# A change to a kernel

A Trainium2 kernel in raw Bass. Each change is traced through the code before it is run; then its result is given, and at the end why.

## The inputs

The reference program's inputs, by name, type and shape:

~~~text
L0_attn_x: float32 [16, 512, 128]
L0_attn_ln1_g: float32 [128]
L0_attn_ln1_b: float32 [128]
L0_attn_WQ: float32 [128, 128]
L0_attn_bQ: float32 [128]
L0_attn_WK: float32 [128, 128]
L0_attn_bK: float32 [128]
L0_attn_WV: float32 [128, 128]
L0_attn_bV: float32 [128]
L0_attn_WO: float32 [128, 128]
L0_attn_bO: float32 [128]
L0_attn_Wg: float32 [128, 128]
L0_attn_bg: float32 [128]
L0_attn_A: float32 [64]
L0_attn_Bw: float32 [128, 64]
L0_attn_Cw: float32 [64, 128]
L0_attn_ln2_g: float32 [128]
L0_attn_ln2_b: float32 [128]
L0_attn_W1: float32 [128, 512]
L0_attn_b1: float32 [512]
L0_attn_W2: float32 [512, 128]
L0_attn_b2: float32 [128]
L0_ffn_norm_weight: float32 [128]
L0_ffn_gate_weight: bfloat16 [8, 128]
L0_ffn_gate_bias: bfloat16 [8]
L0_ffn_mlp1_weight: bfloat16 [8, 256, 128]
L0_ffn_mlp1_bias: bfloat16 [8, 256]
L0_ffn_mlp2_weight: bfloat16 [8, 128, 128]
L0_ffn_mlp2_bias: bfloat16 [8, 128]
~~~

## The kernel

This version passes the check below. Parts that the changes do not touch are left out, as marked.

~~~python
from contextlib import ExitStack
import numpy as np
import concourse.bass as bass
from concourse import mybir
ALU = mybir.AluOpType
ACT = mybir.ActivationFunctionType
AX = mybir.AxisListType
F32 = mybir.dt.float32
BF16 = mybir.dt.bfloat16
B, T, D = 16, 512, 128
P = 128
NT = T // P
H, DH = 16, 8
NPAIR = H // 2
HG = 4
NG = H // HG
NCH = NG * NT
N = 64
DFF = 512
NJ = DFF // P
E, I = 8, 128
VW = 32
NPART = 3
SHIFT = 6 * DH
EPS = 1e-5
LIMIT, ALPHA = 7.0, 1.702
G_LIMIT = float(LIMIT / (1.0 + np.exp(-ALPHA * LIMIT)))
SCALE = float(1.0 / np.sqrt(np.float32(DH)))
NEG = -1e30
TIE = -1e-37
CONSTS = 4
class Signal:
    def __init__(self, sem, per):
        self.sem, self.per = sem, per
def build(nc, a, out):
    with ExitStack() as ctx:
        def sb(name, shape, dt=F32):
            return ctx.enter_context(nc.sbuf_tensor(name, shape, dt))
        def signal(name, per):
            return Signal(ctx.enter_context(nc.semaphore(name)), per)
        ps = ctx.enter_context(nc.psum_tensor("ps", [P, 8, 512], F32))
        def bank(k):
            return ps[:, k, :]
        def bank_t(k):
            return ps[:, k, :].rearrange("p (t d) -> p t d", t=NT)
        def bank_bf2(k):
            return ps[:, k, :].bitcast(BF16)[:, T:]
        def bank_bf(k):
            return ps[:, k, :].bitcast(BF16)[:, 0:T]
# ... lines 50 to 73 left out
        b2st = sb("b2st", [P, P], BF16)
        xl = sb("xl", [P, 2, NT, D])
        stats = sb("stats", [P, NT, 6])
        mv = sb("mv", [P, NT, 2])
# ... lines 78 to 101 left out
        NPT = 4
# ... lines 103 to 149 left out
        ident_set = signal("ident_set", 1)
        masks_set = signal("masks_set", 1)
        weights_in = signal("weights_in", 1)
        experts_in = signal("experts_in", 1)
# ... lines 154 to 156 left out
        consts = signal("consts", 1)
        x_in = signal("x_in", 16)
        xr_in = signal("xr_in", 16)
        xn_copied = signal("xn_copied", 16)
# ... lines 161 to 165 left out
        out_st = signal("out_st", 16)
        stats_ok = signal("stats_ok", 2)
        mv_ok = signal("mv_ok", 1)
        r1_step = signal("r1_step", 2)
        r2_step = signal("r2_step", 4)
        xn_ok = signal("xn_ok", 2)
        xc_ok = signal("xc_ok", 1)
# ... lines 173 to 245 left out
        def apart(eng, b):
            if not isinstance(b, int):
                eng.sem_inc(spare[eng], 1)
        def set_spare(eng, name):
            spare[eng] = ctx.enter_context(nc.semaphore(name))
        def done(signal, batch, count=None):
            value = batch * signal.per + (signal.per if count is None else count)
            if isinstance(value, int) and value <= 0:
                return blank_set.sem, 1
            return signal.sem, value
        x_d = a["x"].rearrange("b (t p) d -> b p t d", p=P)
        o_d = out.rearrange("b (t p) d -> b p t d", p=P)
        def row_of(v):
            return v.rearrange("(o d) -> o d", o=1).broadcast_to([P, v.shape[0]])
        def col_of(v, n=1):
            return v.rearrange("(j p) -> p j", j=n)
        WEIGHTS = [
# ... lines 263 to 266 left out
        LATER_WEIGHTS = [
# ... lines 268 to 275 left out
        EXPERTS = [
# ... lines 277 to 279 left out
        BLANKS = [
# ... lines 281 to 283 left out
        two_ones = float(np.array([0x3F803F80], np.uint32).view(np.float32)[0])
        LATER_BLANKS = [
            (kd[0][:].rearrange("p n t -> p (n t)").bitcast(F32), two_ones), (zrow[:], 0.0), (cp[:], 0.0),
            (qz[0][:], 0.0), (st[:], 0.0),
        ]
        ONES = [(st[N:N + 1], 1.0), *((va[:, i, :, :, DH:DH + 1], 1.0) for i in range(2))]
        ALL_BLANKS = len(BLANKS) + len(LATER_BLANKS)
        N_MASKS = 3 + NPART
        qk_d = nc.dram_tensor("qk_parts", (2, P, 6, T), BF16, kind="Internal").ap()
        nm_d = nc.dram_tensor("minus_maxima", (NPART * H, T), BF16, kind="Internal").ap()
        def at(tensor, b):
            return tensor[b] if isinstance(b, int) else tensor[bass.ds(b, 1)].rearrange("o p t d -> (o p) t d")
        block = ctx.enter_context(nc.Block())
        def schedule(eng, body):
            for b in range(-2, 2):
                body(b, b % 2)
            with eng.Fori(1, B // 2 - 1) as pair:
                body(2 * pair, 0)
                body(2 * pair + 1, 1)
            for b in range(B - 2, B + 1):
                body(b, b % 2)
        def has(b, lo=0):
            return not isinstance(b, int) or lo <= b < B
        def all_set(eng):
            for s, n in ((blank_set, ALL_BLANKS + len(ONES)), (va_set, 1), (ident_set, 2), (weights_in, 16 * len(WEIGHTS)),
                         (later_weights_in, 16 * len(LATER_WEIGHTS)), (consts, CONSTS)):
                eng.wait_ge(s.sem, n)
        def start(b, which):
            return isinstance(b, int) and b == which
        @block.sync
        def _(sp):
            sp.dma_start(xl[:, 0], at(x_d, 0)).then_inc(x_in.sem, 16)
            for dst, src in WEIGHTS:
                sp.dma_start(dst, src).then_inc(weights_in.sem, 16)
            sp.wait_ge(blank_set.sem, len(BLANKS))
            for dst, src in LATER_WEIGHTS:
                sp.dma_start(dst, src, allow_slow_non_contiguous=True).then_inc(later_weights_in.sem, 16)
            def body(b, q):
                if start(b, -2):
                    sp.wait_ge(*done(stats_ok, 0))
                    sp.dma_start(xl[:, 1], at(x_d, 1)).then_inc(x_in.sem, 16)
                elif has(b + 2) and not start(b, -1):
                    sp.wait_ge(*done(xn_ok, b))
                    sp.dma_start(xl[:, q], at(x_d, b + 2)).then_inc(x_in.sem, 16)
                if has(b - 1):
                    sp.wait_ge(*done(ob_ok, b - 1))
                    sp.dma_start(at(o_d, b - 1), ob[:]).then_inc(out_st.sem, 16)
                if has(b):
                    sp.dma_start(xr[:], at(x_d, b)).then_inc(xr_in.sem, 16)
                if start(b, -2):
                    all_set(sp)
                if has(b + 2):
                    sp.wait_ge(*done(stacks_in, b + 1))
                    for n, parts in enumerate((qp, kp)):
                        sp.wait_ge(*done(qklo_ok, b + 2, n + 1))
                        for first, count in ((0, 3), (3, 2), (5, 1)):
                            src = parts[:, 0:count] if n else \
                                parts[:, 3 - count:4 - count].to_broadcast([P, count, T])
                            sp.dma_start(qk_d[n, :, first:first + count], src).then_inc(qk_out.sem, 16)
                    if start(b, -1):
                        sp.wait_ge(stacks_set.sem, 2)
                    sp.wait_ge(*done(sT_ps, b))
                    sp.wait_ge(*done(qk_out, b + 2))
                    for par in range(2):
                        first = 64 * par
                        sp.dma_start(qz[q][first + SHIFT:first + SHIFT + NPART, :, par],
                                     zrow[:].unsqueeze(1).to_broadcast([NPART, NPAIR, T])).then_inc(stacks_in.sem, 16)
                        for n, dst in enumerate((qz[q][first:first + SHIFT, :, par], kd[q][first:first + SHIFT])):
                            src = qk_d[n].rearrange("(p two d) c t -> two (d c) p t", two=2, d=DH)[par]
                            sp.dma_start(dst, src).then_inc(stacks_in.sem, 16)
                if has(b + 1):
                    sp.wait_ge(*done(nmT_ok, b + 1))
                    sp.wait_ge(*done(shift_in, b))
                    sp.dma_start(nm_d, nmT[:]).then_inc(nm_out.sem, 16)
                    sp.wait_ge(*done(nm_out, b + 1))
                    for par in range(2):
                        sp.dma_start(qz[1 - q][64 * par + SHIFT:64 * par + SHIFT + NPART, :, par],
                                     nm_d.rearrange("(r p two) t -> two r p t", r=NPART, two=2)[par]).then_inc(shift_in.sem, 16)
                if has(b + 1):
                    sp.wait_ge(*done(xn_ok, b + 1))
                    sp.wait_ge(*done(x1_ok, b))
                    sp.dma_start(xnr[:], xn[:, 1 - q]).then_inc(xn_copied.sem, 16)
                    sp.wait_ge(*done(xc_ok, b + 1))
                    sp.wait_ge(*done(z_ok, b))
                    sp.dma_start(xcr[:], xc[:, 1 - q]).then_inc(xc_copied.sem, 16)
# ... lines 369 to 371 left out
        def _(pe):
            pe.wait_ge(ident_set.sem, 2)
            pe.wait_ge(experts_in.sem, 16 * len(EXPERTS))
            for k in range(6):
                for c in range(4):
                    if k < 4:
                        src = m1raw[:, 2 * k + c // 2, c % 2, :]
                    else:
                        src = m2raw[:, 4 * (k - 4) + c, :]
                    mm = nc.tensor.transpose(bank_bf(k)[:, P * c:P * (c + 1)], src, identb[:])
                mm.then_inc(expert_ps.sem, 1)
            pe.wait_ge(weights_in.sem, 16 * len(WEIGHTS))
            def score_t(b, q, n):
# ... lines 385 to 388 left out
                if n >= 2:
                    pe.wait_ge(*done(exp_ok, b, n - 1))
                else:
                    pe.wait_ge(*done(hid_ok, b - 1))
                    if isinstance(b, int) and b == 0:
                        for s in (st_ok, qkr_ok, v_ok):
                            pe.wait_ge(*done(s, b + 1))
                w_q = 2 * P if j < NT - 1 else P
                for pr in range(2):
                    p = 2 * g + pr
# ... lines 399 to 402 left out
            def score(b, q, n, pr):
                g, i = n // NT, n % NT
                if n == 0:
                    pe.wait_ge(*done(stacks_in, b))
                    pe.wait_ge(*done(gc_ok, b - 2, E))
                    pe.wait_ge(*done(gpre_ok, b))
                else:
                    pe.wait_ge(*done(mx_ok, b, 2 * n - 1 + pr))
                lo = 0 if i else P
                o = bank(4 + pr).rearrange("p (r k) -> p r k", r=2)
                p = 2 * g + pr
# ... lines 414 to 419 left out
            def values(b, q, n):
                g, j = n // NT, n % NT
                pe.wait_ge(*done(pt_ok, b, n + 1))
                if n == 0:
                    pe.wait_ge(*done(v_ok, b))
                    pe.wait_ge(*done(s_ok, b - 1))
                    if isinstance(b, int) and b == 0:
                        pe.wait_ge(*done(lg_ok, b + 1))
                elif j == 0:
                    pe.wait_ge(*done(ot_ok, b, g))
                w_q = 2 * P if j < NT - 1 else P
                for c in range(HG):
                    mm = nc.tensor.matmul(ps[32 * c:32 * (c + 1), 6, P * j:P * j + w_q], va[:, q, j, HG * g + c, :],
# ... lines 433 to 435 left out
            def turn_out(b, g):
                pe.wait_ge(*done(ot_ok, b, g + 1))
                if g == 0:
                    pe.wait_ge(*done(cb_ok, b - 1))
                else:
                    pe.wait_ge(*done(ao_ok, b, g))
                for t in range(NT):
                    mm = nc.tensor.transpose(bank_t(7)[:, t], ot[:, P * t:P * (t + 1)], ident[:])
                mm.then_inc(ott_ps.sem, 1)
            def turn4(k, src):
                for t in range(NT):
                    mm = nc.tensor.transpose(k[:, P * t:P * (t + 1)], src(t), identb[:] if src(t).dtype == BF16 else ident[:])
                return mm
            def body(b, q):
                main, nxt, nx2 = has(b), has(b + 1), has(b + 2)
                def turn_h0():
                    pe.wait_ge(*done(h0_ok, b + 2))
                    if main:
                        pe.wait_ge(*done(exp_ok, b, NCH))
                    else:
                        for s in (st_ok, qkr_ok, v_ok):
                            pe.wait_ge(*done(s, b + 1))
                    turn4(bank(0), lambda t: h0[:, t]).then_inc(hT_ps.sem, 1)
                def project_qk():
                    pe.wait_ge(*done(hT_ok, b + 2))
                    nc.tensor.matmul(bank(1), wq[:], hT[:], start=True, stop=True).then_inc(q_ps.sem, 1)
                    nc.tensor.matmul(bank(2), wk[:], hT[:], start=True, stop=True).then_inc(k_ps.sem, 1)
                def project_uv():
                    nc.tensor.matmul(bank(0), bw[:], hT[:], start=True, stop=True).then_inc(u_ps.sem, 1)
                    for t in range(NT):
                        mm = nc.tensor.matmul(bank_t(3)[:, t], hT[:, P * t:P * (t + 1)], wv[:], start=True, stop=True)
                    mm.then_inc(v_ps.sem, 1)
                if start(b, -2):
                    pe.wait_ge(expert_sb.sem, 6)
                if nx2 and not main:
                    turn_h0()
                    project_qk()
                    project_uv()
                if start(b, -1):
                    all_set(pe)
                    pe.wait_ge(masks_set.sem, N_MASKS)
                for n in range(NCH + 4):
                    if nxt and n < NCH:
# ... lines 479 to 513 left out
                if nx2:
                    for s in ((nmT_ok, cT_ok) if nxt else ()):
                        pe.wait_ge(*done(s, b + 1))
                    if not main:
                        pe.wait_ge(*done(gpre_ok, b + 1))
                    for t in range(NT):
                        mm = nc.tensor.matmul(bank_t(5)[:, t], hT[:, P * t:P * (t + 1)], wg[:], start=True, stop=True)
                    mm.then_inc(g_ps.sem, 1)
                def up(e):
# ... lines 523 to 526 left out
                    if e == 1:
                        pe.wait_ge(*done(s1_ok, b))
                    elif e >= 2:
                        pe.wait_ge(*done(ga_ok, b, e - 1))
                        pe.wait_ge(*done(gc_ok, b, e - 1))
# ... lines 532 to 534 left out
                def down(e):
                    pe.wait_ge(*done(act_ok, b, e + 1))
                    for t in range(NT):
                        mm = nc.tensor.matmul(bank_t(7)[:, t], act_t[:, e % 3, P * t:P * (t + 1)], m2[:, e], start=False,
                                              stop=e == E - 1, skip_group_check=True)
                    mm.then_inc(down_ps.sem, 1)
                def router():
                    turn4(bank_bf(6), lambda t: nf[:, t]).then_inc(nfT_ps.sem, 1)
                def logits():
                    pe.wait_ge(*done(nfn_ok, b + 2))
                    for t in range(NT):
                        mm = nc.tensor.matmul(bank(6)[:, T // 2 + E * t:T // 2 + E * (t + 1)], nfn[:, P * t:P * (t + 1)], gw[:], start=True, stop=True)
                    mm.then_inc(lg_ps.sem, 1)
                def mlp_up(j):
                    if j == 0:
                        pe.wait_ge(*done(h2T_ok, b))
                    elif j == 1:
                        pe.wait_ge(*done(ga_ok, b, E - 1))
                    elif j == 3:
                        pe.wait_ge(*done(gc_ok, b, E - 1))
                    nc.tensor.matmul(bank((6, 0, 1, 2)[j]), w1[:, P * j:P * (j + 1)], h2T[:], start=True, stop=True).then_inc(w1_ps.sem, 1)
                if main:
# ... lines 557 to 592 left out
                    mm.then_inc(w2_ps.sem, 1)
                elif nx2:
                    pe.wait_ge(later_weights_in.sem, 16 * len(LATER_WEIGHTS))
                    pe.wait_ge(*done(nf_ok, b + 2))
# ... lines 597 to 602 left out
        def _(act):
            for dst, src in EXPERTS:
                act.dma_start(dst, src).then_inc(experts_in.sem, 16)
            for k in range(6):
                act.wait_ge(expert_ps.sem, k + 1)
                dst = m1[:, 2 * k:2 * k + 2].rearrange("p e s i -> p (e s i)") if k < 4 else \
                    m2[:, 4 * (k - 4):4 * (k - 3)].rearrange("p e d -> p (e d)")
                nc.scalar.activation(dst, bank_bf(k), ACT.Copy).then_inc(expert_sb.sem, 1)
            def body(b, q):
                main, nxt, nx2 = has(b), has(b + 1), has(b + 2)
                if has(b - 1):
                    act.wait_ge(*done(z_ok, b - 1))
                    act.wait_ge(*done(w_ok, b - 2))
# ... lines 616 to 622 left out
                def cast_x():
                    act.wait_ge(*done(xn_ok, b + 2))
                    act.wait_ge(*done(xc_copied, b))
                    nc.scalar.activation(xc[:, q], xn[:, q], ACT.Copy).then_inc(xc_ok.sem, 1)
                def norm_h(t):
                    act.wait_ge(*done(r2_step, b + 2))
                    act.wait_ge(*done(hT_ps, b + 1))
                    nc.scalar.activation(h0[:, t], xn[:, q, t], ACT.Copy, scale=r2[:, t:t + 1]).then_inc(h0_ok.sem, 1)
                def hT_in():
                    act.wait_ge(*done(hT_ps, b + 2))
                    act.wait_ge(*done(g_ps, b + 1))
                    nc.scalar.activation(hT[:], bank(0), ACT.Identity, bias=cols["ln1_b"][:], scale=cols["ln1_g"][:]).then_inc(hT_ok.sem, 1)
                def qk_in():
                    act.wait_ge(*done(qk_out, b + 1))
                    for n, (signal_ps, dst, bias) in enumerate(((q_ps, qp, "bQ"), (k_ps, kp, "bK"))):
                        act.wait_ge(*done(signal_ps, b + 2))
                        nc.scalar.activation(dst[:, 0], bank(1 + n), ACT.Identity, bias=cols[bias][:]).then_inc(qkhi_ok.sem, 1)
                if nx2 and not main:
                    cast_x()
                    for t in range(NT):
# ... lines 643 to 649 left out
                for n in range(NCH + 4):
                    if main and n < NCH:
                        act.wait_ge(*done(sT_ps, b, n + 1))
                        if n >= NPT:
                            act.wait_ge(*done(pv_ps, b, n - NPT + 1))
                        else:
                            act.wait_ge(*done(pv_ps, b - 1, NCH - NPT + n + 1))
                        w_q = 2 * P if n % NT < NT - 1 else P
                        src = ps[:, 2 * (n % 2):2 * (n % 2) + 2, :].rearrange("p c (r q) -> p (c r) q", r=2)[:, :, 0:w_q]
                        nc.scalar.activation(pt[:, n % NPT, :, 0:w_q], src, ACT.Exp, scale=SCALE).then_inc(exp_ok.sem, 1)
# ... lines 660 to 684 left out
                def router_in():
                    act.wait_ge(*done(nfT_ps, b + 2))
                    act.wait_ge(*done(nfT_ok, b + 1))
                    act.wait_ge(*done(lg_ps, b + 1))
                    nc.scalar.activation(nfn[:], bank_bf(6), ACT.Copy).then_inc(nfn_ok.sem, 1)
                if main:
# ... lines 691 to 693 left out
                    for e in range(E):
                        act.wait_ge(*done(up_ps, b, e + 1))
                        if e >= 2:
                            act.wait_ge(*done(gc_ok, b, e - 1))
                        else:
                            act.wait_ge(*done(gc_ok, b - 1))
                        act.wait_ge(*(done(act_ok, b, e - 1) if e >= 2 else done(act_ok, b - 1)))
                        nc.scalar.activation(lin[:, e % 2], bank(3 * (e % 2) + 1), ACT.Identity, bias=mbias[:, e, 1:2]).then_inc(lin_ok.sem, 1)
                        nc.scalar.activation(ga[:, e % 2], bank(3 * (e % 2)), ACT.Gelu_apprx_sigmoid, bias=mbias[:, e, 0:1]).then_inc(ga_ok.sem, 1)
# ... lines 703 to 705 left out
                            act.wait_ge(*done(h2T_ps, b))
                            act.wait_ge(*done(w1_ps, b - 1))
                            nc.scalar.activation(h2T[:], bank(6), ACT.Identity, bias=cols["ln2_b"][:], scale=cols["ln2_g"][:]).then_inc(h2T_ok.sem, 1)
                    for j, k in enumerate((6, 0, 1, 2)):
                        act.wait_ge(*done(w1_ps, b, j + 1))
                        if j == 0:
                            act.wait_ge(*done(w2_ps, b - 1))
                        nc.scalar.activation(hid[:, j], bank(k), ACT.Gelu, bias=b1c[:, j:j + 1]).then_inc(hid_ok.sem, 1)
                    act.wait_ge(*done(down_ps, b))
                    act.wait_ge(*done(z_ok, b - 1))
                    nc.scalar.activation(cb[:], bank_t(7), ACT.Copy).then_inc(cb_ok.sem, 1)
                elif nx2:
                    router_in()
            schedule(act, body)
        @block.vector
        def _(dve):
            def finish(b, part):
                if part == 0:
                    dve.wait_ge(*done(zth_ok, b))
                    nc.vector.scalar_tensor_tensor(out=zth[:], in0=zth[:], scalar=1.0, in1=z[:], op0=ALU.add, op1=ALU.mult).then_inc(y_ok.sem, 1)
                else:
                    dve.wait_ge(*done(y_ok, b))
                    dve.wait_ge(*done(s_ok, b))
                    nc.vector.scalar_tensor_tensor(out=sres[:], in0=zth[:], scalar=0.5, in1=sres[:], op0=ALU.mult, op1=ALU.mult).then_inc(w_ok.sem, 1)
            def norm_stats(b, q, tiles):
                if tiles[0] == 0:
                    dve.wait_ge(*done(x_in, b))
                    dve.wait_ge(*done(mv_ok, b - 1))
                for t in tiles:
                    bn = nc.vector.bn_stats(stats[:, t], xl[:, q, t])
                bn.then_inc(stats_ok.sem, 1)
            def norm_moments(b):
                dve.wait_ge(*done(stats_ok, b))
                dve.wait_ge(*done(xn_ok, b - 1))
                apart(dve, b)
                for t in range(NT):
                    bn = nc.vector.bn_aggr(mv[:, t], stats[:, t])
                bn.then_inc(mv_ok.sem, 1)
            def norm_x(b, q, tiles):
                if tiles[0] == 0:
                    dve.wait_ge(*done(r1_step, b))
                    dve.wait_ge(*done(xn_copied, b - 2))
                for t in tiles:
                    ts = nc.vector.tensor_scalar(xn[:, q, t], xl[:, q, t], mv[:, t, 0:1], r1[:, t:t + 1], ALU.subtract, ALU.mult)
                ts.then_inc(xn_ok.sem, 1)
            def squares(b, q, tiles):
                if tiles[0] == 0:
                    dve.wait_ge(*done(xc_ok, b))
                    dve.wait_ge(*done(rs_step, b - 1))
                for t in tiles:
                    tr = nc.vector.tensor_tensor_reduce(junk[:, t], xc[:, q, t], xc[:, q, t], 1.0, 0.0, ALU.mult, ALU.add, sq[:, t:t + 1])
                tr.then_inc(sq_ok.sem, 1)
            def norm_f(b, q, tiles):
                if tiles[0] == 0:
                    dve.wait_ge(*done(rs_step, b))
                    dve.wait_ge(*done(nfT_ps, b - 1))
                for t in tiles:
                    ts = nc.vector.scalar_tensor_tensor(out=nf[:, t], in0=xc[:, q, t], scalar=rs[:, t:t + 1], in1=rows["nw"][:],
                                                        op0=ALU.mult, op1=ALU.mult)
                ts.then_inc(nf_ok.sem, 1)
            def route_rank(b):
                dve.wait_ge(*done(lg_ok, b))
                shape = [P, NT, E, E]
                nc.vector.tensor_tensor(dl[:], lg[:].unsqueeze(2).to_broadcast(shape), lg[:].unsqueeze(3).to_broadcast(shape),
                                        ALU.subtract).then_inc(route.sem, 1)
                nc.vector.tensor_reduce(lmax[:], lg[:], AX.X, ALU.max).then_inc(route.sem, 1)
                dve.wait_ge(*done(route, b, 2))
                nc.vector.tensor_tensor(bt[:], dl[:], tie[:].unsqueeze(1).to_broadcast(shape), ALU.is_gt).then_inc(route.sem, 1)
                nc.vector.tensor_tensor(ld[:], lg[:], lmax[:].unsqueeze(2).to_broadcast([P, NT, E]), ALU.subtract).then_inc(route.sem, 1)
                dve.wait_ge(*done(route, b, 4))
                nc.vector.tensor_reduce(rank[:], bt[:], AX.X, ALU.add).then_inc(route.sem, 1)
            def route_mix(b, part):
                if part == 0:
                    dve.wait_ge(*done(route, b, 5))
                    dve.wait_ge(*done(ex_ok, b))
                    nc.vector.scalar_tensor_tensor(out=exs[:], in0=rank[:], scalar=2.0, in1=ex[:], op0=ALU.is_lt, op1=ALU.mult).then_inc(route.sem, 1)
                    dve.wait_ge(*done(route, b, 6))
                    nc.vector.tensor_reduce(zs[:], exs[:], AX.X, ALU.add).then_inc(route.sem, 1)
                elif part == 1:
                    dve.wait_ge(*done(route, b, 7))
                    nc.vector.reciprocal(zr[:], zs[:]).then_inc(route.sem, 1)
                    dve.wait_ge(*done(route, b, 8))
                    nc.vector.tensor_tensor(cmb[:], exs[:], zr[:].unsqueeze(2).to_broadcast([P, NT, E]), ALU.mult).then_inc(route.sem, 1)
                elif part == 2:
                    dve.wait_ge(*done(route, b, 9))
                    dve.wait_ge(*done(cT_ps, b - 1))
                    nc.vector.tensor_copy(cp[:, :, 0:E], cmb[:]).then_inc(route.sem, 1)
                    dve.wait_ge(*done(route, b, 10))
                    nc.vector.tensor_tensor(cr[:], cmb[:], cp[:, :, 0:E], ALU.subtract).then_inc(route.sem, 1)
                else:
                    dve.wait_ge(*done(route, b, 11))
                    nc.vector.tensor_copy(cp[:, :, E:2 * E], cr[:]).then_inc(route.sem, 1)
                    dve.wait_ge(*done(route, b, 12))
                    nc.vector.tensor_tensor(cp[:, :, 2 * E:3 * E], cr[:], cp[:, :, E:2 * E], ALU.subtract).then_inc(route.sem, 1)
            for dst, value in BLANKS:
                nc.vector.memset(dst, value).then_inc(blank_set.sem, 1)
            norm_stats(0, 0, (0, 1))
            norm_stats(0, 0, (2, 3))
            norm_moments(0)
            for n, (dst, value) in enumerate(LATER_BLANKS):
                nc.vector.memset(dst, value).then_inc(blank_set.sem, 1)
# ... lines 807 to 809 left out
            def later_setup():
                dve.wait_ge(blank_set.sem, ALL_BLANKS)
                dve.wait_ge(va_set.sem, 1)
                for dst, value in ONES:
                    nc.vector.memset(dst, value).then_inc(blank_set.sem, 1)
                dve.wait_ge(later_weights_in.sem, 16 * len(LATER_WEIGHTS))
                nc.vector.tensor_scalar(ncw[0:N, :], cw[0:N, :], -1.0, None, ALU.mult).then_inc(consts.sem, 1)
                nc.vector.tensor_copy(mbias[:, :, 0:1], mb_b[:, :, 0:1]).then_inc(consts.sem, 1)
                nc.vector.tensor_scalar(mbias[:, :, 1:2], mb_b[:, :, 1:2], 1.0, None, ALU.add).then_inc(consts.sem, 1)
                nc.vector.tensor_copy(gbias[:], gbias_b[:]).then_inc(consts.sem, 1)
                all_set(dve)
            def body(b, q):
                main, nxt, nx2 = has(b), has(b + 1), has(b + 2)
                def logits_in():
                    dve.wait_ge(*done(lg_ps, b + 2))
                    dve.wait_ge(*done(route, b + 1))
                    nc.vector.tensor_tensor(lg[:], bank(6)[:, T // 2:T // 2 + NT * E].rearrange("p (t e) -> p t e", e=E),
                                            gbias[:].unsqueeze(1).to_broadcast([P, NT, E]), ALU.add).then_inc(lg_ok.sem, 1)
                def qk_rest():
                    for n, (hi, rest, bias) in enumerate(((qp, qr, "bQ"), (kp, kr, "bK"))):
                        dve.wait_ge(*done(qkhi_ok, b + 2, n + 1))
                        dve.wait_ge(*done(qklo_ok, b + 1, n + 1))
                        nc.vector.scalar_tensor_tensor(out=rest[:], in0=bank(1 + n), scalar=cols[bias][:], in1=hi[:, 0],
                                                       op0=ALU.add, op1=ALU.subtract).then_inc(qkr_ok.sem, 1)
                def v_in():
                    dve.wait_ge(*done(v_ps, b + 2))
                    dve.wait_ge(*done(pv_ps, b))
                    shape = [P, NT, H, DH]
                    nc.vector.tensor_tensor(va[:, q, :, :, 0:DH], bank_t(3).rearrange("p t (h v) -> p t h v", v=DH),
                                            rows["bV"][:].rearrange("p (h v) -> p h v", v=DH).unsqueeze(1).to_broadcast(shape), ALU.add).then_inc(v_ok.sem, 1)
                def recur():
                    dve.wait_ge(*done(u_ps, b + 2))
                    dve.wait_ge(*done(cw_ps, b))
                    nc.vector.tensor_tensor_scan(st[0:N, q], acol[0:N, :].to_broadcast([N, T]), bank(0)[0:N], 0.0, ALU.mult, ALU.add).then_inc(st_ok.sem, 1)
                if nx2 and not main:
                    if not start(b, -2):
                        norm_stats(b + 2, q, (0, 1))
                        norm_stats(b + 2, q, (2, 3))
                        norm_moments(b + 2)
                        norm_x(b + 2, q, (0, 1))
                        norm_x(b + 2, q, (2, 3))
                    squares(b + 2, q, (0, 1))
                    squares(b + 2, q, (2, 3))
                    if start(b, -2):
                        dve.wait_ge(weights_in.sem, 16 * len(WEIGHTS))
                    norm_f(b + 2, q, (0, 1))
                    norm_f(b + 2, q, (2, 3))
                    if start(b, -2):
                        later_setup()
                    qk_rest()
                    recur()
                    v_in()
                for n in range(NCH + 5):
                    g, i = n // NT, n % NT
                    for pr in range(2):
                        step = 2 * n + pr
                        if nxt and n < NCH:
                            lo = 0 if i else P
                            dve.wait_ge(*done(s_ps, b + 1, step + 1))
                            if n == 0:
                                dve.wait_ge(*done(nm_step, b))
                            src = bank(4 + pr).rearrange("p (r k) -> p r k", r=2)[:, :, lo:]
                            h = HG * g + 2 * pr
                            nc.vector.tensor_reduce(mx[:, i, h:h + 2], src, AX.X, ALU.max).then_inc(mx_ok.sem, 1)
                        if has(b - 1) and step in (1, 3):
                            finish(b - 1, step // 2)
                        if nx2 and main:
                            if step in (5, 6):
                                norm_stats(b + 2, q, (0, 1) if step == 5 else (2, 3))
                            if step == 7:
                                norm_moments(b + 2)
                            if step in (12, 13):
                                norm_x(b + 2, q, (0, 1) if step == 12 else (2, 3))
                            if step in (18, 19):
                                squares(b + 2, q, (0, 1) if step == 18 else (2, 3))
                            if step in (26, 28):
                                norm_f(b + 2, q, (0, 1) if step == 26 else (2, 3))
                        if nxt and step in (9, 11, 15, 16):
                            route_mix(b + 1, (9, 11, 15, 16).index(step))
                    if nxt and n == NCH:
                        dve.wait_ge(*done(mx_ok, b + 1))
                        dve.wait_ge(*done(nm_ps, b))
                        nc.vector.tensor_scalar(nm[:, :, 0], mx[:], -1.0, None, ALU.mult).then_inc(nm_step.sem, 1)
                        dve.wait_ge(*done(nm_step, b + 1, 1))
                        nc.vector.scalar_tensor_tensor(out=mr[:], in0=mx[:], scalar=-1.0, in1=nm[:, :, 0], op0=ALU.mult, op1=ALU.subtract).then_inc(nm_step.sem, 1)
                        dve.wait_ge(*done(nm_step, b + 1, 2))
                        nc.vector.tensor_copy(nm[:, :, 1], mr[:]).then_inc(nm_step.sem, 1)
                        dve.wait_ge(*done(nm_step, b + 1, 3))
                        nc.vector.tensor_tensor(nm[:, :, 2], mr[:], nm[:, :, 1], ALU.subtract).then_inc(nm_step.sem, 1)
                    if main and n >= 8 and (n - 8) % NT == 0:
                        g = (n - 8) // NT
                        dve.wait_ge(*done(ott_ps, b, g + 1))
                        if g == 0:
                            dve.wait_ge(*done(aoT_ps, b - 1))
                        o = bank_t(7).rearrange("p t (h v) -> p t h v", v=VW)
                        dve.wait_ge(*done(ao_ok, b, g))
                        nc.vector.reciprocal(rz[:], o[:, :, :, DH]).then_inc(rz_ok.sem, 1)
                        dve.wait_ge(*done(rz_ok, b, g + 1))
                        nc.vector.tensor_tensor(ao[:, :, HG * DH * g:HG * DH * (g + 1)].rearrange("p t (h v) -> p t h v", v=DH),
                                                o[:, :, :, 0:DH], rz[:].unsqueeze(3).to_broadcast([P, NT, HG, DH]), ALU.mult).then_inc(ao_ok.sem, 1)
                if nx2 and main:
                    qk_rest()
                    v_in()
                if nx2 and main:
                    recur()
                if main:
                    dve.wait_ge(*done(cw_ps, b))
                    dve.wait_ge(*done(xn_copied, b))
                    nc.vector.tensor_tensor(s1[:], bank_t(4), xnr[:], ALU.add).then_inc(s1_ok.sem, 1)
                if nx2:
                    dve.wait_ge(*done(g_ps, b + 2))
                    dve.wait_ge(*done(gth_ok, b + 1))
                    nc.vector.tensor_tensor(gpre[:], bank_t(5), rows["bg"][:].unsqueeze(1).to_broadcast([P, NT, D]), ALU.add).then_inc(gpre_ok.sem, 1)
                if main:
                    def clip(e):
                        dve.wait_ge(*done(lin_ok, b, e + 1))
                        nc.vector.tensor_scalar(lin[:, e % 2], lin[:, e % 2], 1.0 - LIMIT, 1.0 + LIMIT, ALU.max, ALU.min).then_inc(clip_ok.sem, 1)
                    def gate(e):
                        dve.wait_ge(*done(ga_ok, b, e + 1))
                        dve.wait_ge(*(done(act_ok, b, e - 1) if e >= 2 else done(act_ok, b - 1)))
                        nc.vector.scalar_tensor_tensor(out=gc[:, e % 2], in0=ga[:, e % 2], scalar=G_LIMIT, in1=bank(3 * (e % 2) + 2),
                                                       op0=ALU.min, op1=ALU.mult).then_inc(gc_ok.sem, 1)
                    clip(0)
                    for e in range(E):
                        gate(e)
                        if e == 0:
                            dve.wait_ge(*done(wo_ps, b))
                            dve.wait_ge(*done(gth_ok, b))
                            dve.wait_ge(*done(x1b_ok, b - 1))
                            dve.wait_ge(*done(h2_ok, b - 1))
                            nc.vector.scalar_tensor_tensor(out=x1[:], in0=gth[:, q], scalar=1.0, in1=bank_t(6), op0=ALU.add, op1=ALU.mult).then_inc(t1_ok.sem, 1)
                        if e == 1:
                            dve.wait_ge(*done(x1_ok, b))
                            for t in range(NT):
                                bn = nc.vector.bn_stats(st2[:, t], x1[:, t])
                            bn.then_inc(st2_ok.sem, 1)
                        dve.wait_ge(*done(gc_ok, b, e + 1))
                        dve.wait_ge(*(done(down_ps, b, e - 2) if e >= 3 else done(down_ps, b - 1)))
                        dve.wait_ge(*done(clip_ok, b, e + 1))
                        nc.vector.tensor_tensor(act_t[:, e % 3], lin[:, e % 2], gc[:, e % 2], ALU.mult).then_inc(act_ok.sem, 1)
                        if e < E - 1:
                            clip(e + 1)
                        if e == 0:
                            dve.wait_ge(*done(t1_ok, b))
                            dve.wait_ge(*done(s1_ok, b))
                            nc.vector.scalar_tensor_tensor(out=x1[:], in0=x1[:], scalar=0.5, in1=s1[:], op0=ALU.mult, op1=ALU.add).then_inc(x1_ok.sem, 1)
                        if e == 1:
                            dve.wait_ge(*done(st2_ok, b))
                            apart(dve, b)
                            for t in range(NT):
                                bn = nc.vector.bn_aggr(mv2[:, t], st2[:, t])
                            bn.then_inc(mv2_ok.sem, 1)
                        if nx2 and e == 4:
                            logits_in()
                elif nx2:
                    logits_in()
                if nx2:
                    dve.wait_ge(*done(nfn_ok, b + 2))
                    nc.vector.tensor_copy(nfT[:, q], nfn[:]).then_inc(nfT_ok.sem, 1)
                    if start(b, -2):
                        dve.wait_ge(masks_set.sem, N_MASKS)
                    route_rank(b + 2)
                if main:
                    dve.wait_ge(*done(cb_ok, b))
                    dve.wait_ge(*done(xc_copied, b))
                    nc.vector.tensor_tensor(z[:], xcr[:], cb[:], ALU.add).then_inc(z_ok.sem, 1)
                if main:
                    dve.wait_ge(*done(w2_ps, b))
                    dve.wait_ge(*done(x1b_ok, b))
                    dve.wait_ge(*done(ob_ok, b - 1))
                    nc.vector.tensor_tensor(sres[:], bank_t(6), x1b[:], ALU.add).then_inc(s_ok.sem, 1)
            set_spare(dve, "dve_waited")
            schedule(dve, body)
        @block.gpsimd
        def _(pool):
            pool.wait_ge(blank_set.sem, len(BLANKS))
            for m in (ident, identb):
                nc.gpsimd.affine_select(out=m[:], in_=m[:], compare_op=ALU.not_equal, fill=1.0, base=0, pattern=[[-1, P]],
                                        channel_multiplier=1).then_inc(ident_set.sem, 1)
            def masks():
                nc.gpsimd.affine_select(out=mask[:, :, 0:P], in_=mask[:, :, 0:P], compare_op=ALU.is_ge, fill=NEG, base=-1, pattern=[[0, 2], [1, P]],
                                        channel_multiplier=-1).then_inc(masks_set.sem, 1)
                nc.gpsimd.affine_select(out=mask[:, :, P:], in_=mask[:, :, P:], compare_op=ALU.is_ge, fill=NEG, base=0, pattern=[[0, 2], [-1, P]],
                                        channel_multiplier=1).then_inc(masks_set.sem, 1)
                nc.gpsimd.affine_select(out=tie[:], in_=tie[:], compare_op=ALU.is_ge, fill=TIE, base=0, pattern=[[-1, E], [1, E]],
                                        channel_multiplier=0).then_inc(masks_set.sem, 1)
                for c in range(NPART):
                    if c:
                        pool.wait_ge(masks_set.sem, 3 + c)
                    nc.gpsimd.affine_select(out=sel[:], in_=sel[:], compare_op=ALU.not_equal, fill=1.0, base=-E * c, pattern=[[-1, E], [0, P]],
                                            channel_multiplier=1).then_inc(masks_set.sem, 1)
            def inv_root(dst, tmp, src, scale, step, b, first, free):
                for s, sb_, c in free:
                    pool.wait_ge(*done(s, sb_, c))
                apart(pool, b)
                nc.gpsimd.tensor_scalar(tmp, src, scale, EPS, ALU.mult, ALU.add).then_inc(step.sem, 1)
                pool.wait_ge(*done(step, b, first + 1))
                nc.gpsimd.tensor_tensor(dst, tmp, half[:], ALU.pow).then_inc(step.sem, 1)
            def body(b, q):
                main, nxt, nx2 = has(b), has(b + 1), has(b + 2)
                for n in range(NCH + 1):
                    if main and n < NCH:
                        s = n % NPT
                        pool.wait_ge(*done(exp_ok, b, n + 1))
                        apart(pool, b)
                        sel1 = nc.gpsimd.affine_select(out=pt[:, s, :, 0:P], in_=pt[:, s, :, 0:P], compare_op=ALU.is_ge, fill=0.0, base=0,
                                                       pattern=[[0, HG], [1, P]], channel_multiplier=-1)
                        if n % NT < NT - 1:
                            sel1 = nc.gpsimd.affine_select(out=pt[:, s, :, P:], in_=pt[:, s, :, P:], compare_op=ALU.is_ge, fill=0.0, base=-1,
                                                           pattern=[[0, HG], [-1, P]], channel_multiplier=1)
                        sel1.then_inc(pt_ok.sem, 1)
                    if n == 1 and has(b - 1):
                        pool.wait_ge(*done(w_ok, b - 1))
                        pool.wait_ge(*done(xr_in, b - 1))
                        pool.wait_ge(*done(out_st, b - 2))
                        nc.gpsimd.tensor_tensor(ob[:], sres[:], xr[:], ALU.add).then_inc(ob_ok.sem, 1)
                    if nx2 and n == 4:
                        pool.wait_ge(*done(mv_ok, b + 2))
                        inv_root(r1[:], r1t[:], mv[:, :, 1], 1.0, r1_step, b + 2, 0, ((xn_ok, b + 1, None),))
                    if nx2 and n == 6:
                        pool.wait_ge(*done(r1_step, b + 2))
                        nc.gpsimd.tensor_tensor(vv[:], mv[:, :, 1], r1[:], ALU.mult).then_inc(r2_step.sem, 1)
                        pool.wait_ge(*done(r2_step, b + 2, 1))
                        nc.gpsimd.tensor_tensor(vt[:], vv[:], r1[:], ALU.mult).then_inc(r2_step.sem, 1)
                        pool.wait_ge(*done(r2_step, b + 2, 2))
                        inv_root(r2[:], v2t[:], vt[:], 1.0, r2_step, b + 2, 2, ((h0_ok, b + 1, None),))
                    if start(b, -2) and n == 10:
                        masks()
                        nc.gpsimd.memset(va[:], 0.0).then_inc(va_set.sem, 1)
                    if start(b, -1) and n == NCH:
                        nc.gpsimd.memset(kd[1][:].rearrange("p n t -> p (n t)").bitcast(F32), two_ones).then_inc(stacks_set.sem, 1)
                        nc.gpsimd.memset(qz[1][:], 0.0).then_inc(stacks_set.sem, 1)
                    if nx2 and n == 10:
                        pool.wait_ge(*done(sq_ok, b + 2))
                        inv_root(rs[:], sqm[:], sq[:], 1.0 / D, rs_step, b + 2, 0, ((nf_ok, b + 1, None),))
                if nx2:
                    for n, (parts, rest) in enumerate(((qp, qr), (kp, kr))):
                        pool.wait_ge(*done(qkr_ok, b + 2, n + 1))
                        apart(pool, b)
                        nc.gpsimd.tensor_scalar(parts[:, 1], rest[:], 1.0, 0.0, ALU.mult, ALU.add).then_inc(qkmid_ok.sem, 1)
                        pool.wait_ge(*done(qkmid_ok, b + 2, n + 1))
                        nc.gpsimd.tensor_tensor(parts[:, 2], rest[:], parts[:, 1], ALU.subtract).then_inc(qklo_ok.sem, 1)
                if main:
                    pool.wait_ge(*done(mv2_ok, b))
                    inv_root(r3[:], r3t[:], mv2[:, :, 1], 1.0, r3_step, b, 0, ((h2_ok, b - 1, None),))
                    pool.wait_ge(*done(r3_step, b))
                    pool.wait_ge(*done(h2T_ps, b - 1))
                    apart(pool, b)
                    for t in range(NT):
                        ts = nc.gpsimd.tensor_scalar(h2[:, t], x1[:, t], mv2[:, t, 0:1], r3[:, t:t + 1], ALU.subtract, ALU.mult)
                    ts.then_inc(h2_ok.sem, 1)
                    pool.wait_ge(*done(s_ok, b - 1))
                    nc.gpsimd.tensor_tensor(x1b[:], x1[:], rows["b2"][:].unsqueeze(1).to_broadcast([P, NT, D]), ALU.add).then_inc(x1b_ok.sem, 1)
# ... lines 1063 to 1065 left out
_NAMES = {
# ... lines 1067 to 1074 left out
def kernel(**inputs):
    import concourse.bacc as bacc
    from concourse.bass_utils import run_bass_kernel_spmd as run
    nc = bacc.Bacc("TRN2", target_bir_lowering=False, num_devices=1)
    arrays, args = {}, {}
    for short, name in _NAMES.items():
        v = np.ascontiguousarray(inputs[name])
        arrays[name] = v
        args[short] = nc.dram_tensor(name, v.shape, mybir.dt.from_np(v.dtype), kind="ExternalInput").ap()
    out = nc.dram_tensor("out", (B, T, D), F32, kind="ExternalOutput").ap()
    build(nc, args, out)
    return run(nc, [arrays], core_ids=[0]).results[0]["out"]
~~~

## The check

Each version is built for the chip and then run in the instruction-level simulator with its race detector on. The run must end, and the outputs must be finite and agree with the reference within bounds. A version can fail by a data race, a semaphore race, a deadlock, NaN or inf, wrong values, a read of memory that it has not written, or a refusal by the build. The simulator fills memory that was never written with NaN and refuses most reads of bytes that still belong to an earlier tile.

## Change 1, to the kernel above

~~~diff
--- before.py
+++ after.py
@@ -315,14 +315,13 @@
             sp.dma_start(xl[:, 0], at(x_d, 0)).then_inc(x_in.sem, 16)
             for dst, src in WEIGHTS:
                 sp.dma_start(dst, src).then_inc(weights_in.sem, 16)
+            sp.wait_ge(*done(stats_ok, 0))
+            sp.dma_start(xl[:, 1], at(x_d, 1)).then_inc(x_in.sem, 16)
             sp.wait_ge(blank_set.sem, len(BLANKS))
             for dst, src in LATER_WEIGHTS:
                 sp.dma_start(dst, src, allow_slow_non_contiguous=True).then_inc(later_weights_in.sem, 16)
             def body(b, q):
-                if start(b, -2):
-                    sp.wait_ge(*done(stats_ok, 0))
-                    sp.dma_start(xl[:, 1], at(x_d, 1)).then_inc(x_in.sem, 16)
-                elif has(b + 2) and not start(b, -1):
+                if has(b + 2) and not start(b, -2) and not start(b, -1):
                     sp.wait_ge(*done(xn_ok, b))
                     sp.dma_start(xl[:, q], at(x_d, b + 2)).then_inc(x_in.sem, 16)
                 if has(b - 1):
@@ -842,20 +841,23 @@
                     dve.wait_ge(*done(cw_ps, b))
                     nc.vector.tensor_tensor_scan(st[0:N, q], acol[0:N, :].to_broadcast([N, T]), bank(0)[0:N], 0.0, ALU.mult, ALU.add).then_inc(st_ok.sem, 1)
                 if nx2 and not main:
-                    if not start(b, -2):
-                        norm_stats(b + 2, q, (0, 1))
-                        norm_stats(b + 2, q, (2, 3))
-                        norm_moments(b + 2)
+                    if start(b, -1):
                         norm_x(b + 2, q, (0, 1))
                         norm_x(b + 2, q, (2, 3))
                     squares(b + 2, q, (0, 1))
                     squares(b + 2, q, (2, 3))
                     if start(b, -2):
+                        norm_stats(1, 1, (0, 1))
+                        norm_stats(1, 1, (2, 3))
+                        norm_moments(1)
                         dve.wait_ge(weights_in.sem, 16 * len(WEIGHTS))
                     norm_f(b + 2, q, (0, 1))
                     norm_f(b + 2, q, (2, 3))
                     if start(b, -2):
                         later_setup()
+                    else:
+                        dve.wait_ge(masks_set.sem, N_MASKS)
+                        route_rank(0)
                     qk_rest()
                     recur()
                     v_in()
@@ -872,7 +874,7 @@
                             h = HG * g + 2 * pr
                             nc.vector.tensor_reduce(mx[:, i, h:h + 2], src, AX.X, ALU.max).then_inc(mx_ok.sem, 1)
                         if has(b - 1) and step in (1, 3):
-                            finish(b - 1, step // 2)
+                            finish(b - 1, (1, 3).index(step))
                         if nx2 and main:
                             if step in (5, 6):
                                 norm_stats(b + 2, q, (0, 1) if step == 5 else (2, 3))
@@ -882,8 +884,8 @@
                                 norm_x(b + 2, q, (0, 1) if step == 12 else (2, 3))
                             if step in (18, 19):
                                 squares(b + 2, q, (0, 1) if step == 18 else (2, 3))
-                            if step in (26, 28):
-                                norm_f(b + 2, q, (0, 1) if step == 26 else (2, 3))
+                            if step in (27, 29):
+                                norm_f(b + 2, q, (0, 1) if step == 27 else (2, 3))
                         if nxt and step in (9, 11, 15, 16):
                             route_mix(b + 1, (9, 11, 15, 16).index(step))
                     if nxt and n == NCH:
@@ -966,9 +968,8 @@
                 if nx2:
                     dve.wait_ge(*done(nfn_ok, b + 2))
                     nc.vector.tensor_copy(nfT[:, q], nfn[:]).then_inc(nfT_ok.sem, 1)
-                    if start(b, -2):
-                        dve.wait_ge(masks_set.sem, N_MASKS)
-                    route_rank(b + 2)
+                    if not start(b, -2):
+                        route_rank(b + 2)
                 if main:
                     dve.wait_ge(*done(cb_ok, b))
                     dve.wait_ge(*done(xc_copied, b))
@@ -1018,7 +1019,7 @@
                             sel1 = nc.gpsimd.affine_select(out=pt[:, s, :, P:], in_=pt[:, s, :, P:], compare_op=ALU.is_ge, fill=0.0, base=-1,
                                                            pattern=[[0, HG], [-1, P]], channel_multiplier=1)
                         sel1.then_inc(pt_ok.sem, 1)
-                    if n == 1 and has(b - 1):
+                    if n == 2 and has(b - 1):
                         pool.wait_ge(*done(w_ok, b - 1))
                         pool.wait_ge(*done(xr_in, b - 1))
                         pool.wait_ge(*done(out_st, b - 2))
~~~

### Trace

1. The hunks, in order.
 - SP prologue: the `xl[:, 1]` load and its `stats_ok` wait move ahead of `LATER_WEIGHTS`. In `body`, the b = -2 case goes and the reload stays for b >= 0 (`x_in`, `xl`).
 - DVE start-up: `norm_stats(1)` and `norm_moments(1)` move from b = -1 to b = -2, between `squares(0)` and the weights wait (`stats`, `mv`, `stats_ok`, `mv_ok`). `norm_x(1)` stays at b = -1. `route_rank(0)` moves to b = -1, with the `masks_set` wait.
 - `finish` gets its part through `(1, 3).index(step)`.
 - `norm_f` moves from steps 26, 28 to 27, 29.
 - The tail `route_rank(b + 2)` is skipped at b = -2.
 - Pool: `ob` moves from n = 1 to n = 2.

2. SP prologue. Can the earlier `sp.wait_ge(*done(stats_ok, 0))`, value 2, block SP for ever? DVE clears BLANKS, then runs `norm_stats(0, 0, ...)`. That waits for `x_in` 16, from a load issued before the new wait, and for `done(mv_ok, -1)`, which becomes `blank_set` 1. Neither needs LATER_WEIGHTS, so SP moves on. The second x load is issued only after stats of batch 0 exist, so `x_in` 16 was already met by the first load alone, and 32 then means both landed. The Trainium skill on DMA warns about two loads in flight on one semaphore; this wait keeps them apart.

3. Reload of `xl` in `body`. At b = 0: `has(2)` is true, the wait is `xn_ok` 2, and the destination is `xl[:, 0]`. At b = 1: `xn_ok` 4, destination `xl[:, 1]`. At b = 14: `has(16)` is false. For a loop value `has` is true and `start` is false, so the load happens. The sequence is unchanged.

4. `norm_stats(1, 1, ...)` at b = -2. It waits for `x_in` 32 and `mv_ok` 1. The first covers the load of `xl[:, 1]`. The second says `bn_aggr` of batch 0 has finished with `stats`. The increments bring `stats_ok` to 4. This part holds.

5. `norm_moments(1)` at b = -2 writes `mv[:, t]` for all four t. Its waits are `stats_ok` 4 and `done(xn_ok, 0)`, value 2. Who reads the batch 0 contents of `mv`?
 - DVE `norm_x(0)` reads `mv[:, t, 0:1]`; `xn_ok` 2 covers it.
 - Pool, b = -2, n = 4: `inv_root(r1[:], r1t[:], mv[:, :, 1], ...)`. `norm_x` waits for `r1_step` 2, so `xn_ok` 2 covers this read too.
 - Pool, b = -2, n = 6: `nc.gpsimd.tensor_tensor(vv[:], mv[:, :, 1], r1[:], ALU.mult).then_inc(r2_step.sem, 1)`. It waits only for `r1_step` 2, so it and `norm_x(0)` are released by the same value and run beside each other.

6. Does any DVE wait before the new `bn_aggr` imply `r2_step` >= 1?
 - `squares(0)` waits for `xc_ok` 1 and `done(rs_step, -1)`, which is `blank_set` 1. `xc_ok` comes from ACT `cast_x()`, which waits for `xn_ok` and `done(xc_copied, -2)`, the latter again a blank value. It is called first in ACT's start-up block, ahead of the `norm_h` part that waits for `r2_step`. So `xc_ok` says nothing about `r2_step`.
 - `x_in` 32 follows `stats_ok` 2, which precedes even `r1`.
 - `mv_ok` 1 and `stats_ok` 4 are DVE's own.
 - `norm_f(0)` waits for `rs_step` 2, which Pool raises at n = 10 after `vv`, but `norm_f` stands after the new block. The weights wait also comes after it and says nothing of Pool.
 - The lines at 807 to 809 are left out. They close the prologue, where `norm_x(0)` must be issued; no printed line there or elsewhere in front of the block waits for `r2_step`.

7. What ordered it before? The old place was b = -1, after `qk_rest()` of b = -2. That waits for `qkhi_ok` 1 and 2, from ACT `qk_in`, which needs `q_ps`, then `hT_ok`, `hT_ps`, `h0_ok`, and `norm_h` with `done(r2_step, 0)`, value 4. `norm_f(0)` before it also waited for `rs_step`. Both implied that `vv` had read `mv`. Moving the block ahead of both drops that chain. In the loop, `norm_moments(b + 2)` at step 7 follows the previous trip's `qk_rest`, so it stays covered. The hole is at start-up only.

8. Is the pair a real overlap? Pool reads `mv[:, :, 1]` over four tiles; DVE `bn_aggr` writes `mv[:, t]`, both columns. The bytes are the same, the engines differ, and one access is a write. In time, `vv` probably runs early while DVE does squares and stats, so values may well come out right, but no semaphore relates the two.

9. `route_rank(0)` at b = -1. `logits_in()` at b = -2 gave `lg_ok` 1, and the masks come from Pool at b = -2, n = 10. `route_mix(0)` follows at steps 9 to 16 of b = -1. `logits_in` for batch 1 waits for all of `route` of batch 0 at the end of b = -1, after both. The tail `route_rank(1)` follows. Increments stay in order: 5 in rank, 7 in mix. Closed.

10. `finish`: 1 // 2 = 0 and 3 // 2 = 1, the same as index 0 and 1. `norm_f` at 27 and 29: `rs_step(b + 2)` comes from Pool at n = 10, fed by squares at 18 and 19; one step later weakens no wait on `nf`. PE's consuming lines are partly left out, but `nf_ok` still rises by 2 per batch.

11. `ob` at n = 2. Pool first does `pt` for n = 2 on `exp_ok` 3 of the batch. SP's `ob_ok(b - 1)` wait is met one chunk later. Nothing printed on the path to `exp_ok` 3 of batch b needs `ob_ok(b - 1)`; its stacks and shifts were issued a body earlier. At b = 16 the loop still reaches n = 2. No cycle appears.

12. Weighing: the prologue load, routing, `finish`, `norm_f` and `ob` close. The start-up write of `mv` by DVE against Pool's `vv` read has no ordering on any printed path and would be met in the first body, before any other doubt. The race detector should be expected to report it whatever the timing, so the forecast is a data race on `mv`.

Verdict before the run: it fails with a data race (chance of passing: 7 in 100).

### Result

The version failed with a data race.

~~~text
RaceCondition: Single-core race (core 0)
WRITE(mv) without proper synchronization with prior op READ(mv) which is Pool instruction #10, but this WRITE is only synchronized with Pool instructions through #9.
Prior Instruction I-6769 :  PL TensorTensor wait:S[r1_step]>=2 out=[dt.float32@vv_set:[[4, 128], [1, 4]]] in=[dt.float32@mv_set+1:[[8, 128], [2, 4]], dt.float32@r1_set:[[4, 128], [1, 4]]] op=AluOpType.mult  update:S[r2_step]++1
Current Instruction I-4799 : DVE BNStatsAggregate wait:S[xn_ok]>=2 out=[dt.float32@mv_set:[[8, 128], [1, 2]]] in=[dt.float32@stats_set:[[24, 128], [1, 6]]] 
~~~

## Trying a fix

Steps 5 to 7 found it: the read of `mv` in Pool instruction #10 is the `vv` product, and the DVE `bn_aggr` waiting for `xn_ok` 2 knows Pool only through #9. The early `norm_moments(1)` must wait for `r2_step` 1.

~~~diff
--- before.py
+++ after.py
@@ -850,4 +850,5 @@
                         norm_stats(1, 1, (0, 1))
                         norm_stats(1, 1, (2, 3))
+                        dve.wait_ge(*done(r2_step, 0, 1))
                         norm_moments(1)
                         dve.wait_ge(weights_in.sem, 16 * len(WEIGHTS))
~~~

The first `r2_step` increment is attached to the `vv` product, so the wait orders that read before the write. Pool reaches it from `mv_ok` 1 and `r1_step` 2, without batch 1, so no cycle arises. Later `r2_step` increments each follow an earlier one through Pool's own waits, so they do not race with this wait. The remaining risk is a second fault in the moved routing or in left-out lines; the printed paths there close. Chance of passing: 88 in 100.

The patched version passed the check.

The run confirms the patch in the simulator; it was not run on a chip. It cures the fault and keeps the change, giving up only the overlap of batch 1's `bn_aggr` with `vv` at start-up. Batch 1's first `r2_step` increment is ordered by Pool's wait for `mv_ok` 2, which DVE raises after the new wait. The other hunks were not run alone.

## Why change 1 failed

The rule, from the message and the code: a count proves only the work ordered before its increments, not other work that the same value releases. `norm_f(0)` and `qk_rest()` protected these lines before the change. The Trainium skill's big-picture page calls unsynchronised access by independent engines a real hazard. On a chip a late `vv` would take batch 1's variance and spoil batch 0's `r2`; whether timing ever gets there was not run.

The trace in hindsight. The forecast before the first run was right. Steps 5 and 6 decided it, and step 7 correctly named the old protection.

Step 9, "5 in rank, 7 in mix", is false: `route_mix` has 8 increments, 6 to 13. Step 11, "its stacks and shifts were issued a body earlier", is false for the stacks: SP body b loads those of batch b + 2, so they come two bodies earlier; the shifts come one earlier.

Steps 6, 10 and 11 partly rested on left-out start-up, PE or ACT lines. The patched version's pass settles, for the simulator, the doubts over the prologue load, `route_rank(0)`, `norm_f` and `ob`, taken together.

To carry over. When a producer that overwrites a shared buffer moves earlier, list every reader of the old contents and check that some remaining wait implies each one's completion. A signal raised by one reader does not by itself cover a reader on another engine released by the same value.
